# Layer 1: residual tile loads for the first two outputs of each image issued ahead of the trip that uses them

A Trainium2 kernel in raw Bass, reviewed for correctness before it was run.

## The reference

~~~python
import numpy as np
import jax
import jax.numpy as jnp
def _softmax(x, axis=-1):
    return jax.nn.softmax(x, axis=axis)
def _gelu(x):
    return jax.nn.gelu(x, approximate=True)
def _silu(x):
    return jax.nn.silu(x)
def _sigmoid(x):
    return jax.nn.sigmoid(x)
def _layernorm(x, axis=-1, eps=1e-5):
    m = jnp.mean(x, axis=axis, keepdims=True)
    v = jnp.var(x, axis=axis, keepdims=True)
    return (x - m) / jnp.sqrt(v + eps)
def _scatter_add(tgt, idx, src, axis=0):
    return tgt.at[idx].add(src)
def _segment_sum(src, seg, n):
    return jax.ops.segment_sum(src, seg, n)
kernel_name = 'mk_conv_seq_d2_conv_nchw512_3c52a3'
def setup_inputs(seed: int = 0):
    np.random.seed(seed)
    _w = jnp.asarray
    def _rec_inputs():
        import jax
        import jax.numpy as jnp
        _gk = jax.random.key(seed)
        x = -0.0002928 + 1 * jax.random.normal(jax.random.fold_in(_gk, 1), (8, 512, 32, 32), jnp.float32)
        return x
    x = _rec_inputs()
    def _L0_conv_setup():
        import jax, jax.numpy as jnp
        import numpy as np
        GROUPS = 32
        def group_norm(x, scale, bias, groups=GROUPS, eps=1e-05):
            B, C, H, W = x.shape
            xf = x.astype(jnp.float32).reshape(B, groups, C // groups, H, W)
            mean = xf.mean(axis=(2, 3, 4), keepdims=True)
            var = xf.var(axis=(2, 3, 4), keepdims=True)
            xf = (xf - mean) * jax.lax.rsqrt(var + eps)
            xf = xf.reshape(B, C, H, W)
            return (xf * scale[None, :, None, None] + bias[None, :, None, None]).astype(x.dtype)
        key = jax.random.key(seed)
        ks = jax.random.split(key, 7)
        B, C, H, W = (8, 512, 32, 32)
        x = jax.random.normal(ks[0], (B, C, H, W), dtype=jnp.float32)
        gn_scale = jnp.ones((C,), jnp.float32)
        gn_bias = jnp.zeros((C,), jnp.float32)
        qkv_w = jax.random.normal(ks[1], (3 * C, C), jnp.float32) * (1.0 / np.sqrt(C))
        qkv_b = jnp.zeros((3 * C,), jnp.float32)
        proj_w = jax.random.normal(ks[2], (C, C), jnp.float32) * (1.0 / np.sqrt(C))
        proj_b = jnp.zeros((C,), jnp.float32)
        return {'x': x, 'gn_scale': gn_scale, 'gn_bias': gn_bias, 'qkv_w': qkv_w, 'qkv_b': qkv_b, 'proj_w': proj_w, 'proj_b': proj_b}
    _L0_conv_all = _L0_conv_setup()
    _L0_conv_in = {k: v for k, v in _L0_conv_all.items() if k in ('gn_scale', 'gn_bias', 'qkv_w', 'qkv_b', 'proj_w', 'proj_b', )}
    del _L0_conv_all
    def _L1_conv_setup():
        import jax, jax.numpy as jnp
        import numpy as np
        B, C, H, W = (2, 512, 64, 64)
        DQK = C // 8
        key = jax.random.key(seed)
        ks = jax.random.split(key, 8)
        s = 0.05
        return {'x': jax.random.normal(ks[0], (B, C, H, W), jnp.float32), 'Wq': jax.random.normal(ks[1], (DQK, C), jnp.float32) * s, 'bq': jax.random.normal(ks[2], (DQK,), jnp.float32) * s, 'Wk': jax.random.normal(ks[3], (DQK, C), jnp.float32) * s, 'bk': jax.random.normal(ks[4], (DQK,), jnp.float32) * s, 'Wv': jax.random.normal(ks[5], (C, C), jnp.float32) * s, 'bv': jax.random.normal(ks[6], (C,), jnp.float32) * s, 'gamma': jax.random.normal(ks[7], (1,), jnp.float32)}
    _L1_conv_all = _L1_conv_setup()
    _L1_conv_in = {k: v for k, v in _L1_conv_all.items() if k in ('Wq', 'bq', 'Wk', 'bk', 'Wv', 'bv', 'gamma', )}
    del _L1_conv_all
    return {
        "x": x,
        "L0_conv_gn_scale": _L0_conv_in["gn_scale"],
        "L0_conv_gn_bias": _L0_conv_in["gn_bias"],
        "L0_conv_qkv_w": _L0_conv_in["qkv_w"],
        "L0_conv_qkv_b": _L0_conv_in["qkv_b"],
        "L0_conv_proj_w": _L0_conv_in["proj_w"],
        "L0_conv_proj_b": _L0_conv_in["proj_b"],
        "L1_conv_Wq": _L1_conv_in["Wq"],
        "L1_conv_bq": _L1_conv_in["bq"],
        "L1_conv_Wk": _L1_conv_in["Wk"],
        "L1_conv_bk": _L1_conv_in["bk"],
        "L1_conv_Wv": _L1_conv_in["Wv"],
        "L1_conv_bv": _L1_conv_in["bv"],
        "L1_conv_gamma": _L1_conv_in["gamma"],
    }
def reference(x, L0_conv_gn_scale, L0_conv_gn_bias, L0_conv_qkv_w, L0_conv_qkv_b, L0_conv_proj_w, L0_conv_proj_b, L1_conv_Wq, L1_conv_bq, L1_conv_Wk, L1_conv_bk, L1_conv_Wv, L1_conv_bv, L1_conv_gamma):
    import jax
    import jax.numpy as jnp
    def _L0_conv_ref(x, gn_scale, gn_bias, qkv_w, qkv_b, proj_w, proj_b):
        import jax, jax.numpy as jnp
        import numpy as np
        GROUPS = 32
        def group_norm(x, scale, bias, groups=GROUPS, eps=1e-05):
            B, C, H, W = x.shape
            xf = x.astype(jnp.float32).reshape(B, groups, C // groups, H, W)
            mean = xf.mean(axis=(2, 3, 4), keepdims=True)
            var = xf.var(axis=(2, 3, 4), keepdims=True)
            xf = (xf - mean) * jax.lax.rsqrt(var + eps)
            xf = xf.reshape(B, C, H, W)
            return (xf * scale[None, :, None, None] + bias[None, :, None, None]).astype(x.dtype)
        B, C, H, W = x.shape
        num_heads = 8
        head_dim = C // num_heads
        N = H * W
        h = group_norm(x, gn_scale, gn_bias)
        hf = h.reshape(B, C, N)
        qkv = jnp.einsum('oc,bcn->bon', qkv_w, hf) + qkv_b[None, :, None]
        q, k, v = jnp.split(qkv, 3, axis=1)
        q = q.reshape(B, num_heads, head_dim, N)
        k = k.reshape(B, num_heads, head_dim, N)
        v = v.reshape(B, num_heads, head_dim, N)
        scale = 1.0 / np.sqrt(head_dim).astype(np.float32)
        attn = jnp.einsum('bhcn,bhcm->bhnm', q * scale, k)
        attn = jax.nn.softmax(attn, axis=-1)
        out = jnp.einsum('bhnm,bhcm->bhcn', attn, v)
        out = out.reshape(B, C, N)
        out = jnp.einsum('oc,bcn->bon', proj_w, out) + proj_b[None, :, None]
        return x + out.reshape(B, C, H, W)
    def _L1_conv_ref(x, Wq, bq, Wk, bk, Wv, bv, gamma):
        import jax, jax.numpy as jnp
        import numpy as np
        B, C, H, W = (2, 512, 64, 64)
        DQK = C // 8
        b, c, h, w = x.shape
        n = h * w
        xf = x.reshape(b, c, n)
        q = jnp.einsum('dc,bcn->bnd', Wq, xf) + bq
        k = jnp.einsum('dc,bcn->bdn', Wk, xf) + bk[:, None]
        scores = jnp.einsum('bnd,bdm->bnm', q, k)
        atten = jax.nn.softmax(scores, axis=-1)
        v = jnp.einsum('dc,bcn->bdn', Wv, xf) + bv[:, None]
        res = jnp.einsum('bcj,bij->bci', v, atten)
        out = res.reshape(b, c, h, w) * gamma + x
        return out
    def _gn(v, G=32, eps=1e-5):
        B_, C_, H_, W_ = v.shape
        g = v.reshape(B_, G, C_ // G, H_, W_)
        m = jnp.mean(g, axis=(2, 3, 4), keepdims=True)
        s = jnp.var(g, axis=(2, 3, 4), keepdims=True)
        return ((g - m) / jnp.sqrt(s + eps)).reshape(v.shape)
    def _ln_c(v, eps=1e-6):
        m = jnp.mean(v, axis=1, keepdims=True)
        s = jnp.var(v, axis=1, keepdims=True)
        return (v - m) / jnp.sqrt(s + eps)
    def _ln_t(v, eps=1e-5):
        m = jnp.mean(v, axis=-1, keepdims=True)
        s = jnp.var(v, axis=-1, keepdims=True)
        return (v - m) / jnp.sqrt(s + eps)
    def _to_tokens(v):
        B_, C_, H_, W_ = v.shape
        return v.reshape(B_, C_, H_ * W_).transpose(0, 2, 1)
    def _from_tokens(t, like):
        B_, C_, H_, W_ = like.shape
        return t.transpose(0, 2, 1).reshape(B_, C_, H_, W_)
    x = _L0_conv_ref(x, L0_conv_gn_scale, L0_conv_gn_bias, L0_conv_qkv_w, L0_conv_qkv_b, L0_conv_proj_w, L0_conv_proj_b)
    x = _L1_conv_ref(x, L1_conv_Wq, L1_conv_bq, L1_conv_Wk, L1_conv_bk, L1_conv_Wv, L1_conv_bv, L1_conv_gamma)
    return x
_drawn_inputs = setup_inputs
def setup_inputs(seed=0):
    import zlib
    import numpy as np
    out = dict(_drawn_inputs(seed))
    spreads = {'L0_conv_gn_scale': (1.0, 0.2),
     'L0_conv_gn_bias': (0.0, 0.1),
     'L0_conv_qkv_b': (0.0, 0.1),
     'L0_conv_proj_b': (0.0, 0.1)}
    factors = {'L1_conv_bq': 7.372, 'L1_conv_bk': 8.0, 'L1_conv_bv': 8.0}
    for name, (base, spread) in spreads.items():
        noise = np.random.default_rng([zlib.crc32(name.encode()), seed]).standard_normal(out[name].shape)
        drawn = base * np.exp(spread * noise) if base else spread * noise
        out[name] = jnp.asarray(drawn.astype(out[name].dtype))
    for name, factor in factors.items():
        out[name] = (out[name] * factor).astype(out[name].dtype)
    return out
~~~

## The kernel before

This version passed the check below.

Parts that the change does not touch are left out, as marked.

~~~python
from contextlib import ExitStack
import concourse.bass as bass
from concourse import mybir
F32 = mybir.dt.float32
F32R = mybir.dt.float32r
I32 = mybir.dt.int32
ALU = mybir.AluOpType
ACT = mybir.ActivationFunctionType
AX_X = mybir.AxisListType.X
P = 128
B, C, N = 8, 512, 1024
KC = C // P
BANK = 512
HALVES = N // BANK
HEADS, HD = 8, 64
PAIRS = HEADS // 2
QT = N // P
KT = N // P
UNIT = 4
UQ = UNIT * P // 2
GROUP = 16
DQK = 64
EPS = 1e-5
S_BANK, T_BANK, O_BANK = 0, 4, 6
QK_ITEMS = 2 * PAIRS * HALVES
V_ITEMS = N // P
PJ_ITEMS = KC * HALVES
STEPS = HEADS * QT
UNITS = STEPS // UNIT
def layer0(nc, x, w_qkv, w_proj, gn_scale, gn_bias, b_qk, b_v, b_proj, eye, x1_dram):
    q_dram = [nc.dram_tensor(f"q_{p}_scratch", (C, N), F32, kind="Internal").ap() for p in ("hi", "lo")]
    k_dram = [nc.dram_tensor(f"k_{p}_scratch", (C, N), F32, kind="Internal").ap() for p in ("hi", "lo")]
    v_dram = nc.dram_tensor("v_scratch", (HEADS, N, HD), F32, kind="Internal").ap()
    with ExitStack() as ctx:
        def sb(name, shape, dt=F32):
            return ctx.enter_context(nc.sbuf_tensor(name, shape, dt))
        def sem(name):
            return ctx.enter_context(nc.semaphore(name))
        ps = ctx.enter_context(nc.psum_tensor("ps0", [P, 8, BANK], F32))
# ... lines 40 to 96 left out
        o_chain = sem("o_chain")
        o_done = sem("o_done")
        o_moved = [sem(f"o_moved_{i}") for i in range(2)]
        xr_in = sem("xr_in")
# ... lines 101 to 112 left out
        SPLITS = KC + 1
# ... lines 114 to 120 left out
        NEWTON = 4
        GN_LINKS = 16 + 3 * NEWTON
        with nc.Block() as block:
            @block.sync
            def _(sp):
# ... lines 126 to 146 left out
                with sp.Fori(0, B) as b:
# ... lines 148 to 152 left out
                    for i in range(QK_ITEMS):
# ... lines 154 to 159 left out
                        if i in (1, 2):
                            if i == 1:
                                for slot in range(2):
                                    sp.wait_ge(v_stored[slot], v_count)
                            load_v(i - 1, i - 1)
                        if 5 <= i < 11:
                            if i == 5:
                                for slot in range(2):
                                    sp.wait_ge(qk_stored[slot], b * 16 * QK_ITEMS + 64)
                            load_stack(slice(0, HD), 0, i - 5)
                    for n in range(6):
                        load_stack(slice(HD, P), 1, n)
                    h_count = sp.to_reg(b * SPLITS + SPLITS)
                    qk_count = sp.to_reg(b * 16 * QK_ITEMS + 16 * QK_ITEMS)
                    for slot in range(2):
                        sp.wait_ge(qk_stored[slot], qk_count)
                    sp.wait_ge(h_lo_done, h_count)
                    load_x((b + 1) % B)
# ... lines 178 to 192 left out
            def _(pool):
                def move_unit(u, slot, head_pair, e, half):
                    if slot is not None:
                        pool.wait_ge(o_done, u + 1)
                    for part in range(2):
                        for c in range(2):
                            dst = ho[part][e * HD:(e + 1) * HD, bass.ds(head_pair, 1),
                                           half * BANK + c * UQ:half * BANK + (c + 1) * UQ]
                            src = o_stage[c * HD:(c + 1) * HD, slot, part:part + 1, :]
                            pool.dma_start(dst.bitcast(F32), src.bitcast(F32)).then_inc(o_moved[slot], 16)
                pool.wait_ge(w_hi_done, 1)
                nc.gpsimd.tensor_tensor(w_parts[1][2], w_raw[2], w_parts[0][2].bitcast(F32), ALU.subtract).then_inc(wv_lo_done, 1)
# ... lines 205 to 273 left out
            def _(dve):
# ... lines 275 to 364 left out
                def unit_out(u, par, wait_stage, k_stage):
# ... lines 366 to 372 left out
                    nc.vector.tensor_tensor(o_stage[:, par, 1, :], r_bc[:, par, :], o_stage[:, par, 0, :].bitcast(F32),
                                            ALU.subtract).then_inc(o_done, 1)
                def pair_steps(s0, u0, back, pair, first, last):
                    for i in range(2 * QT):
# ... lines 377 to 391 left out
                        if last:
# ... lines 393 to 395 left out
                            if i % UNIT != 0:
                                piece = i - i // UNIT - 1
                                if piece < 2 * KC:
                                    norm_stats(b_next, piece // 2, piece % 2)
                                else:
                                    norm_chain(b_next, piece - 2 * KC)
                    if last:
                        norm_chain(b_next, 4)
                def qk_lo(b, i):
                    tile = i // 2
# ... lines 406 to 435 left out
                with dve.Fori(0, B) as b:
                    b_next = b + 1
                    for i in range(V_ITEMS):
                        dve.wait_ge(qkv_ready, b * (QK_ITEMS + V_ITEMS) + i + 1)
# ... lines 440 to 442 left out
                    for i in range(QK_ITEMS - 1):
                        if i == QK_ITEMS - 2:
                            row_max(b * STEPS, 0)
                        qk_lo(b, i)
                    for slot in range(2):
                        dve.wait_ge(v_stored[slot], b * V_ITEMS * 8 + V_ITEMS * 8)
                    over_pairs(dve, b, pair_steps)
                    unit_out(b * UNITS + UNITS - 1, 1, True, (b * UNITS + UNITS - 2) * 32)
# ... lines 451 to 462 left out
            def _(pe):
                THREE = ((0, 0), (0, 1), (1, 0))
# ... lines 465 to 486 left out
                            last = nc.tensor.transpose(ps[:, T_BANK + j, k * P:(k + 1) * P],
                                                       pr[:, t % 2, (4 * j + k) * P:(4 * j + k + 1) * P], ident[:])
                        last.then_inc(t_ready, 1)
                def sums_across(par):
                    for j in range(2):
                        last = nc.tensor.transpose(ps[:, O_BANK + par, UQ + j * P:UQ + (j + 1) * P], r_rep[:, j, :], ident[:])
                    last.then_inc(pv_ready, 1)
                def values(par, e, k_tiles):
                    for k in k_tiles:
                        for c in range(2):
                            nc.tensor.matmul(ps[c * HD:(c + 1) * HD, O_BANK + par, 0:UQ], v_sb[:, e, k, :],
                                                    pt[:, par, k, c * UQ:(c + 1) * UQ], start=(k == 0), stop=(k == KT - 1))
                def project(k, items):
                    for j in items:
                        o, half = j // 2, j % 2
                        for n, (w, h) in enumerate(THREE):
                            last = nc.tensor.matmul(ps[:, j, :], wp[w][:, k, o * P:(o + 1) * P],
                                                    ho[h][:, k, half * BANK:(half + 1) * BANK],
                                                    start=(k == 0 and n == 0), stop=(k == KC - 1 and n == 2))
                        if k == KC - 1:
                            last.then_inc(pj_ready, 1)
                        elif j == PJ_ITEMS - 1:
                            last.then_inc(pj_read, 1)
                def pair_steps(s0, u0, back, pair, first, last):
                    for i in range(2 * QT):
                        if not (last and i == 2 * QT - 1):
                            j = i + 1
                            if not (first and j == 1):
                                pe.wait_ge(exp_done, s0 + i)
                            if j % QT == 0:
                                e = (j // QT) % 2
                                h = pair * 2 + j // QT
                                pe.wait_ge(qk_loaded[e], head_loads(s0, j // QT) * 96)
                            scores(s0 + j, (j // QT) % 2, j % QT)
                        if not (first and i < UNIT):
                            k = i // UNIT - 1
                            if i % UNIT == 0:
                                pe.wait_ge(t_act, s0 + i)
                                pe.wait_ge(v_loaded[(k // 2) % 2], head_loads(s0, k // 2) * 16)
                                if not (first and k < 2):
                                    pe.wait_ge(o_done, u0 + k - 1 if first else back + k + 1)
                            values(k % 2, (k // 2) % 2, range(2 * (i % UNIT), 2 * (i % UNIT) + 2))
                            if i % UNIT == UNIT - 1:
                                pe.wait_ge(rep_done, u0 + k + 1)
                                sums_across(k % 2)
                        if last and i == 2 * QT - 1:
                            for slot in range(2):
                                pe.wait_ge(o_moved[slot], (b * UNITS + 4) * 32)
                            pe.wait_ge(exp_done, s0 + i)
                            project(0, range(0, 2))
                        pe.wait_ge(exp_done, s0 + i + 1)
                        if not (first and i == 0):
                            pe.wait_ge(t_act, s0 + i)
                            pe.wait_ge(t_dve, s0 + i)
                        if first and i == 0:
                            pe.wait_ge(qk_lo_done, b * QK_ITEMS + 14)
                        transposes(i % QT)
                        if last and i == 2 * QT - 1:
                            project(0, range(2, 4))
                        if first and i == 0:
                            queries_keys(b, QK_ITEMS - 1)
                        if first and i == UNIT - 1:
                            pe.wait_ge(qk_lo_done, b * QK_ITEMS + 16)
                def head_loads(s0, d):
                    return (s0 + 2 * QT * (d // 2)) // (2 * QT) + 1
                pe.wait_ge(wv_lo_done, 1)
                with pe.Fori(0, B) as b:
                    for i in range(V_ITEMS):
                        if i >= 4:
                            pe.wait_ge(v_done, b * V_ITEMS + i - 3)
                        for k in range(KC):
                            if i == 0:
                                pe.wait_ge(h_lo_done, b * SPLITS + k + 1)
                            if i == V_ITEMS // 2 and k == KC - 1:
                                pe.wait_ge(h_lo_done, b * SPLITS + SPLITS)
                            for n, (h, w) in enumerate(THREE):
                                last = nc.tensor.matmul(ps[:, i % 4, :], ho[h][:, k, i * P:(i + 1) * P],
                                                        wq[w][:, k, 2 * C:3 * C],
                                                        start=(k == 0 and n == 0), stop=(k == KC - 1 and n == 2))
                        last.then_inc(qkv_ready, 1)
                    pe.wait_ge(w_lo_done, 2)
                    for i in range(QK_ITEMS - 1):
                        if i == QK_ITEMS - 2:
                            pe.wait_ge(qk_lo_done, b * QK_ITEMS + 10)
                            pe.wait_ge(qk_loaded[0], (b * PAIRS + 1) * 96)
                            scores(b * STEPS, 0, 0)
                        queries_keys(b, i)
                    pe.wait_ge(w_lo_done, 3)
                    pe.wait_ge(qk_lo_done, b * QK_ITEMS + 12)
                    over_pairs(pe, b, pair_steps)
                    pe.wait_ge(o_done, b * UNITS + UNITS - 2)
                    pe.wait_ge(t_act, b * STEPS + STEPS)
                    values(1, 1, range(KT // 2))
                    pe.wait_ge(t_dve, b * STEPS + STEPS)
                    values(1, 1, range(KT // 2, KT))
                    pe.wait_ge(rep_done, b * UNITS + UNITS)
                    sums_across(1)
                    project(0, range(4, 6))
                    for slot in range(2):
                        pe.wait_ge(o_moved[slot], (b * UNITS + 4 * 2) * 32)
                    project(1, range(0, 6))
                    pe.wait_ge(o_done, b * UNITS + UNITS)
                    project(0, range(6, 8))
                    project(1, range(6, 8))
                    for k in range(2, KC):
                        for slot in range(2):
                            pe.wait_ge(o_moved[slot], (b * UNITS + 4 * (k + 1)) * 32)
                        project(k, range(PJ_ITEMS))
                    pe.wait_ge(pj_done, b * PJ_ITEMS + 1)
def layer1(nc, x1_dram, w_qk, w_v, b_qk, b_v, gamma, eye, out):
    L1_STEPS, L1_UNITS = QT, QT // UNIT
    OUTS = L1_UNITS * KC
    LAST = L1_STEPS - 1
    SPLITS = ((0, 1), (2,), (3,), ())
    with ExitStack() as ctx:
        def sb(name, shape, dt=F32):
            return ctx.enter_context(nc.sbuf_tensor(name, shape, dt))
        def sem(name):
            return ctx.enter_context(nc.semaphore(name))
        ps = ctx.enter_context(nc.psum_tensor("ps1", [P, 8, BANK], F32))
        wqk = [sb(f"wqk_{p}", [P, KC, P], F32R) for p in ("hi", "lo")]
        wv = [sb(f"wv_{p}", [P, KC, C], F32R) for p in ("hi", "lo")]
        x_sb = sb("x_sb", [P, 2, N])
        xs = [sb(f"xs_{p}", [P, KC, N], F32R) for p in ("hi", "lo")]
        q_lo = sb("q_lo", [DQK, N], F32R)
        q_st = sb("l1_q_st", [P, N], F32R)
        k_hh = sb("l1_k_hh", [P, N], F32R)
        k_ll = sb("l1_k_ll", [P, N], F32R)
        vt = [sb(f"vt_{p}", [P, KT, C], F32R) for p in ("hi", "lo")]
        v_tmp = sb("v_tmp", [P, 3, BANK])
        pt = [sb(f"l1_pt_{p}", [P, 2, KT, UNIT * P], F32R) for p in ("hi", "lo")]
        pr = sb("l1_pr", [P, 2, N])
        x_res = sb("x_res", [P, 2, BANK])
        o_sb = sb("o_sb", [P, 2, BANK])
        r_rep = sb("l1_r_rep", [P, UNIT, P])
        r_bc = sb("l1_r_bc", [P, 2, BANK])
        ident = sb("l1_ident", [P, P])
        bv_row = sb("l1_bv_row", [P, C])
        par = sb("l1_par", [P, 2])
        neg_max = sb("l1_neg_max", [P, 4])
        row_sum = sb("l1_row_sum", [P, 2, UNIT])
        r_inv = sb("l1_r_inv", [P, UNIT])
        bqk_sb, gamma_sb = par[:, 0:1], par[:, 1:2]
        raw_qk = v_tmp[:].rearrange("p a n -> p (a n)")[:, 0:KC * P].rearrange("p (k o) -> p k o", k=KC)
        first_x = pt[1][:, 1, :, :].bitcast(F32).rearrange("p t q -> p (t q)").rearrange("p (k n) -> p k n", k=KC)
        raw_v = pr[:].rearrange("p a n -> p (a n)").rearrange("p (k o) -> p k o", k=KC)
        consts_in = sem("l1_consts_in")
        wqk_in = sem("wqk_in")
        wv_in = sem("wv_in")
        first_x_in = [sem(f"first_x_in_{k}") for k in range(KC)]
        x_in = [sem(f"l1_x_in_{i}") for i in range(2)]
        w_hi_done = sem("l1_w_hi_done")
        setup_done = sem("l1_setup_done")
        x_hi_done = sem("x_hi_done")
        x_lo_done = sem("x_lo_done")
        qk_ready = sem("qk_ready")
        v_ready = sem("v_ready")
        qk_hi_done = sem("l1_qk_hi_done")
        qk_lo_done = sem("l1_qk_lo_done")
        stacked = sem("stacked")
        v_tmp_done = sem("v_tmp_done")
        v_hi_done = sem("v_hi_done")
        v_lo_done = sem("v_lo_done")
        s_ready = sem("l1_s_ready")
        max_done = sem("l1_max_done")
        exp_done = sem("l1_exp_done")
        t_ready = sem("l1_t_ready")
        t_hi = sem("t_hi")
        t_lo = sem("t_lo")
        inv_done = sem("l1_inv_done")
        rep_done = sem("l1_rep_done")
        bc_ready = sem("bc_ready")
        bc_done = sem("l1_bc_done")
        pv_ready = sem("l1_pv_ready")
        o_scaled = sem("o_scaled")
        o_done = sem("l1_o_done")
        res_in = [sem(f"res_in_{i}") for i in range(2)]
        out_stored = [sem(f"out_stored_{i}") for i in range(2)]
        with nc.Block() as block:
            @block.sync
            def _(sp):
                def load_x(b, k):
                    sp.dma_start(x_sb[:, k % 2, :], x1_dram[b, k * P:(k + 1) * P, :]).then_inc(x_in[k % 2], 16)
                def load_res(b, j):
                    half, c = j // KC, j % KC
                    sp.dma_start(x_res[:, j % 2, :], x1_dram[b, c * P:(c + 1) * P, half * BANK:(half + 1) * BANK]
                                 ).then_inc(res_in[j % 2], 16)
                sp.dma_start(raw_qk, w_qk.rearrange("(k p) o -> p k o", p=P)).then_inc(wqk_in, 16)
                for k in range(KC):
                    sp.dma_start(first_x[:, k, :], x1_dram[0, k * P:(k + 1) * P, :]).then_inc(first_x_in[k], 16)
                sp.dma_start(bqk_sb, b_qk).then_inc(consts_in, 16)
                sp.dma_start(gamma_sb, gamma.broadcast_to([P, 1])).then_inc(consts_in, 16)
                sp.dma_start(bv_row[:], b_v.broadcast_to([P, C])).then_inc(consts_in, 16)
                sp.dma_start(ident[:], eye).then_inc(consts_in, 16)
                sp.dma_start(raw_v, w_v.rearrange("(k p) o -> p k o", p=P)).then_inc(wv_in, 16)
                with sp.Fori(0, B) as b:
                    b_next = (b + 1) % B
                    for k in range(2):
                        sp.wait_ge(x_lo_done, b * KC + k + 3)
                        load_x(b_next, k)
                    for half in range(HALVES):
                        cols = slice(half * BANK, (half + 1) * BANK)
                        sp.wait_ge(qk_lo_done, b * 2 + half + 1)
                        for dst, src in ((q_st[DQK:P, cols], q_lo[:, cols]), (k_hh[0:DQK, cols], k_hh[DQK:P, cols]),
                                         (k_ll[0:DQK, cols], k_ll[DQK:P, cols])):
                            sp.dma_start(dst.bitcast(F32), src.bitcast(F32)).then_inc(stacked, 16)
                    for j in range(OUTS):
                        if j in (2, 3):
                            sp.wait_ge(x_lo_done, b * KC + KC + j - 1)
                            load_x(b_next, j)
                        if j >= 2:
                            sp.wait_ge(o_done, b * OUTS + j - 1)
                        load_res(b, j)
                    stored = sp.to_reg(b * OUTS * 8 + OUTS * 8)
                    for slot in range(2):
                        sp.wait_ge(out_stored[slot], stored)
            @block.gpsimd
            def _(pool):
                with pool.Fori(0, B) as b:
                    for j in range(OUTS):
                        half, c = j // KC, j % KC
                        pool.wait_ge(o_done, b * OUTS + j + 1)
                        pool.dma_start(out[b, c * P:(c + 1) * P, half * BANK:(half + 1) * BANK],
                                       o_sb[:, j % 2, :]).then_inc(out_stored[j % 2], 16)
                for slot in range(2):
                    pool.wait_ge(out_stored[slot], B * OUTS * 8)
            @block.scalar
            def _(act):
                def split_hi(b_next, k):
                    act.wait_ge(x_in[k % 2], (b_next - 1) * 32 + (k // 2) * 16 + 16)
                    nc.scalar.activation(xs[0][:, k, :], x_sb[:, k % 2, :], ACT.Copy).then_inc(x_hi_done, 1)
                def v_hi(b, i):
                    act.wait_ge(v_tmp_done, b * V_ITEMS + i + 1)
                    nc.scalar.activation(vt[0][:, i, :], v_tmp[:, i % 3, :], ACT.Copy).then_inc(v_hi_done, 1)
                def exp(b, t):
                    act.wait_ge(max_done, b * L1_STEPS + t + 1)
                    nc.scalar.activation(pr[:, t % 2, :],
                                         ps[:, S_BANK + 2 * (t % 2):S_BANK + 2 * (t % 2) + 2, :].rearrange("p a n -> p (a n)"),
                                         ACT.Exp, bias=neg_max[:, t % 4:t % 4 + 1], scale=1.0,
                                         accum_out=row_sum[:, t // UNIT, t % UNIT:t % UNIT + 1]).then_inc(exp_done, 1)
                def probs_hi(b, t):
                    for j in range(2):
                        act.wait_ge(t_ready, b * 2 * L1_STEPS + 2 * t + j + 1)
                        nc.scalar.activation(pt[0][:, t // UNIT, 4 * j:4 * j + 4, (t % UNIT) * P:(t % UNIT + 1) * P],
                                             ps[:, T_BANK + j, :].rearrange("p (k q) -> p k q", k=4), ACT.Copy).then_inc(t_hi, 1)
                def bc_copy(b, unit):
                    act.wait_ge(bc_ready, b * L1_UNITS + unit + 1)
                    nc.scalar.activation(r_bc[:, unit, :], ps[:, T_BANK, :], ACT.Copy).then_inc(bc_done, 1)
                act.wait_ge(wqk_in, 16)
                nc.scalar.activation(wqk[0][:], raw_qk, ACT.Copy).then_inc(w_hi_done, 1)
                for k in range(KC):
                    act.wait_ge(first_x_in[k], 16)
                    nc.scalar.activation(xs[0][:, k, :], first_x[:, k, :], ACT.Copy).then_inc(x_hi_done, 1)
                act.wait_ge(wv_in, 16)
                nc.scalar.activation(wv[0][:], raw_v, ACT.Copy).then_inc(w_hi_done, 1)
                act.wait_ge(consts_in, 64)
                with act.Fori(0, B) as b:
                    for half in range(HALVES):
                        act.wait_ge(qk_ready, b * HALVES + half + 1)
                        for dst, rows in ((q_st, slice(0, DQK)), (k_hh, slice(DQK, P))):
                            nc.scalar.activation(dst[rows, half * BANK:(half + 1) * BANK], ps[rows, half, :], ACT.Identity,
                                                 bias=bqk_sb[rows, :], scale=1.0).then_inc(qk_hi_done, 1)
                    v_hi(b, 0)
                    v_hi(b, 1)
                    v_hi(b, 2)
                    exp(b, 0)
                    for t in range(UNIT):
                        probs_hi(b, t)
                        v_hi(b, t + 3)
                        exp(b, t + 1)
                    v_hi(b, V_ITEMS - 1)
                    bc_copy(b, 0)
                    for t in range(UNIT, L1_STEPS):
                        if t < LAST:
                            exp(b, t + 1)
                        for k in SPLITS[t - UNIT]:
                            split_hi(b + 1, k)
                        probs_hi(b, t)
                    bc_copy(b, 1)
            @block.vector
            def _(dve):
                def split_lo(b, k):
                    dve.wait_ge(x_hi_done, b * KC + k + 1)
                    nc.vector.tensor_tensor(xs[1][:, k, :], x_sb[:, k % 2, :], xs[0][:, k, :].bitcast(F32),
                                            ALU.subtract).then_inc(x_lo_done, 1)
                def v_biased(b, i):
                    dve.wait_ge(v_ready, b * V_ITEMS + i + 1)
                    if i >= 3:
                        dve.wait_ge(v_lo_done, b * V_ITEMS + i - 2)
                    nc.vector.tensor_tensor(v_tmp[:, i % 3, :], ps[:, O_BANK + i % 2, :], bv_row[:],
                                            ALU.add).then_inc(v_tmp_done, 1)
                def v_lo(b, i):
                    dve.wait_ge(v_hi_done, b * V_ITEMS + i + 1)
                    nc.vector.tensor_tensor(vt[1][:, i, :], v_tmp[:, i % 3, :], vt[0][:, i, :].bitcast(F32),
                                            ALU.subtract).then_inc(v_lo_done, 1)
                def row_max(b, t):
                    dve.wait_ge(s_ready, b * L1_STEPS + t + 1)
                    nc.vector.tensor_reduce(neg_max[:, t % 4:t % 4 + 1],
                                            ps[:, S_BANK + 2 * (t % 2):S_BANK + 2 * (t % 2) + 2, :].rearrange("p a n -> p (a n)"),
                                            AX_X, ALU.max, negate=True).then_inc(max_done, 1)
                def probs_lo(b, t):
                    for j in range(2):
                        dve.wait_ge(t_hi, b * 2 * L1_STEPS + 2 * t + j + 1)
                        dst = (slice(None), t // UNIT, slice(4 * j, 4 * j + 4), slice((t % UNIT) * P, (t % UNIT + 1) * P))
                        nc.vector.tensor_tensor(pt[1][dst], ps[:, T_BANK + j, :].rearrange("p (k q) -> p k q", k=4),
                                                pt[0][dst].bitcast(F32), ALU.subtract).then_inc(t_lo, 1)
                def inverse_sums(b, unit):
                    dve.wait_ge(exp_done, b * L1_STEPS + (unit + 1) * UNIT)
                    nc.vector.reciprocal(r_inv[:], row_sum[:, unit, :]).then_inc(inv_done, 1)
                    dve.wait_ge(inv_done, b * L1_UNITS + unit + 1)
                    nc.vector.tensor_copy(r_rep[:], r_inv[:].unsqueeze(2).broadcast_to([P, UNIT, P])).then_inc(rep_done, 1)
                def output(b, j):
                    if j % KC == 0:
                        dve.wait_ge(bc_done, b * L1_UNITS + j // KC + 1)
                    dve.wait_ge(pv_ready, b * OUTS + j + 1)
                    if j >= 2:
                        dve.wait_ge(out_stored[j % 2], b * OUTS * 8 + (j // 2) * 16)
                    else:
                        dve.wait_ge(res_in[j], b * OUTS * 8 + 16)
                    nc.vector.tensor_tensor(o_sb[:, j % 2, :], ps[:, O_BANK + j % 2, :], r_bc[:, j // KC, :],
                                            ALU.mult).then_inc(o_scaled, 1)
                    if j >= 2:
                        dve.wait_ge(res_in[j % 2], b * OUTS * 8 + (j // 2) * 16 + 16)
                    dve.wait_ge(o_scaled, b * OUTS + j + 1)
                    nc.vector.scalar_tensor_tensor(o_sb[:, j % 2, :], o_sb[:, j % 2, :], gamma_sb, x_res[:, j % 2, :],
                                                   ALU.mult, ALU.add).then_inc(o_done, 1)
                dve.wait_ge(w_hi_done, 1)
                nc.vector.tensor_tensor(wqk[1][:], raw_qk, wqk[0][:].bitcast(F32), ALU.subtract).then_inc(setup_done, 1)
                for k in range(KC):
                    dve.wait_ge(x_hi_done, k + 1)
                    nc.vector.tensor_tensor(xs[1][:, k, :], first_x[:, k, :], xs[0][:, k, :].bitcast(F32),
                                            ALU.subtract).then_inc(x_lo_done, 1)
                dve.wait_ge(w_hi_done, 2)
                nc.vector.tensor_tensor(wv[1][:], raw_v, wv[0][:].bitcast(F32), ALU.subtract).then_inc(setup_done, 1)
                dve.wait_ge(consts_in, 64)
                dve.wait_ge(setup_done, 2)
                with dve.Fori(0, B) as b:
                    for half in range(HALVES):
                        cols = slice(half * BANK, (half + 1) * BANK)
                        for n, (dst, hi, rows) in enumerate(((q_lo, q_st, slice(0, DQK)), (k_ll, k_hh, slice(DQK, P)))):
                            dve.wait_ge(qk_hi_done, b * 2 * HALVES + 2 * half + n + 1)
                            last = nc.vector.scalar_tensor_tensor(dst[rows, cols], ps[rows, half, :], bqk_sb[rows, :],
                                                                  hi[rows, cols].bitcast(F32), ALU.add, ALU.subtract)
                        last.then_inc(qk_lo_done, 1)
                    v_biased(b, 0)
                    v_biased(b, 1)
                    v_lo(b, 0)
                    v_biased(b, 2)
                    v_lo(b, 1)
                    row_max(b, 0)
                    v_lo(b, 2)
                    for t in range(UNIT):
                        v_biased(b, t + 3)
                        if t == 0:
                            row_max(b, 1)
                        probs_lo(b, t)
                        if t == UNIT - 1:
                            inverse_sums(b, 0)
                        v_lo(b, t + 3)
                        if t < UNIT - 1:
                            row_max(b, t + 2)
                    v_biased(b, V_ITEMS - 1)
                    v_lo(b, V_ITEMS - 1)
                    row_max(b, UNIT + 1)
                    for t in range(UNIT, L1_STEPS):
                        if UNIT < t < LAST:
                            row_max(b, t + 1)
                        for k in SPLITS[t - UNIT]:
                            split_lo(b + 1, k)
                        if t < LAST:
                            output(b, t - UNIT)
                        probs_lo(b, t)
                    inverse_sums(b, 1)
                    for j in range(KC - 1, OUTS):
                        output(b, j)
            @block.tensor
            def _(pe):
                THREE = ((0, 0), (0, 1), (1, 0))
                def queries_keys(b, half):
                    for k in range(KC):
                        for n, (w, h) in enumerate(THREE):
                            last = nc.tensor.matmul(ps[:, half, :], wqk[w][:, k, :], xs[h][:, k, half * BANK:(half + 1) * BANK],
                                                    start=(k == 0 and n == 0), stop=(k == KC - 1 and n == 2))
                    last.then_inc(qk_ready, 1)
                def values(b, i):
                    if i >= 2:
                        pe.wait_ge(v_tmp_done, b * V_ITEMS + i - 1)
                    for k in range(KC):
                        for n, (h, w) in enumerate(THREE):
                            last = nc.tensor.matmul(ps[:, O_BANK + i % 2, :], xs[h][:, k, i * P:(i + 1) * P], wv[w][:, k, :],
                                                    start=(k == 0 and n == 0), stop=(k == KC - 1 and n == 2))
                    last.then_inc(v_ready, 1)
                def scores(b, t):
                    if t >= 2:
                        pe.wait_ge(exp_done, b * L1_STEPS + t - 1)
                    for half in range(HALVES):
                        for n, k_parts in enumerate((k_hh, k_ll)):
                            last = nc.tensor.matmul(ps[:, S_BANK + 2 * (t % 2) + half, :], q_st[:, t * P:(t + 1) * P],
                                                    k_parts[:, half * BANK:(half + 1) * BANK], start=(n == 0), stop=(n == 1))
                    last.then_inc(s_ready, 1)
                def transposes(b, t):
                    pe.wait_ge(exp_done, b * L1_STEPS + t + 1)
                    if t == UNIT:
                        pe.wait_ge(bc_done, b * L1_UNITS + 1)
                    for j in range(2):
                        if t > 0:
                            pe.wait_ge(t_lo, b * 2 * L1_STEPS + 2 * (t - 1) + j + 1)
                        for k in range(4):
                            last = nc.tensor.transpose(ps[:, T_BANK + j, k * P:(k + 1) * P],
                                                       pr[:, t % 2, (4 * j + k) * P:(4 * j + k + 1) * P], ident[:])
                        last.then_inc(t_ready, 1)
                def sums_across(b, unit):
# ... lines 899 to 903 left out
                def outputs(b, j, k_tiles):
                    unit, c = j // KC, j % KC
                    if k_tiles[0] == 0:
# ... lines 907 to 910 left out
                        if j >= 2:
                            pe.wait_ge(o_scaled, b * OUTS + j - 1)
                    for k in k_tiles:
                        if j == 0 and k == KT - 1:
# ... lines 915 to 921 left out
                with pe.Fori(0, B) as b:
# ... lines 923 to 951 left out
                    sums_across(b, 1)
                    for j in range(KC, OUTS):
                        outputs(b, j, range(KT))
                    pe.wait_ge(o_scaled, b * OUTS + OUTS - 1)
def build(nc, arrays):
    def dram_in(name):
        return nc.dram_tensor(name, arrays[name].shape, F32, kind="ExternalInput").ap()
    t = {name: dram_in(name) for name in arrays}
    out = nc.dram_tensor("out", (B, C, N), F32, kind="ExternalOutput").ap()
    x1 = nc.dram_tensor("x1_scratch", (B, C, N), F32, kind="Internal").ap()
# ... lines 962 to 992 left out
~~~

## The change

The residual tiles for outputs 0 and 1 of an image no longer wait their turn inside that image's trip. Image 0's pair is loaded before the loop. Each trip ends by loading the next image's pair as soon as the matching output slot has been stored. The sync queue then issues only tiles 2 to 7 in the middle of a trip, and the first outputs of each image find their residuals already on chip.

~~~diff
--- before.py
+++ after.py
@@ -678,8 +678,10 @@
                 sp.dma_start(gamma_sb, gamma.broadcast_to([P, 1])).then_inc(consts_in, 16)
                 sp.dma_start(bv_row[:], b_v.broadcast_to([P, C])).then_inc(consts_in, 16)
                 sp.dma_start(ident[:], eye).then_inc(consts_in, 16)
                 sp.dma_start(raw_v, w_v.rearrange("(k p) o -> p k o", p=P)).then_inc(wv_in, 16)
+                for j in range(2):
+                    load_res(0, j)
                 with sp.Fori(0, B) as b:
                     b_next = (b + 1) % B
                     for k in range(2):
                         sp.wait_ge(x_lo_done, b * KC + k + 3)
@@ -689,18 +691,18 @@
                         sp.wait_ge(qk_lo_done, b * 2 + half + 1)
                         for dst, src in ((q_st[DQK:P, cols], q_lo[:, cols]), (k_hh[0:DQK, cols], k_hh[DQK:P, cols]),
                                          (k_ll[0:DQK, cols], k_ll[DQK:P, cols])):
                             sp.dma_start(dst.bitcast(F32), src.bitcast(F32)).then_inc(stacked, 16)
-                    for j in range(OUTS):
+                    for j in range(2, OUTS):
                         if j in (2, 3):
                             sp.wait_ge(x_lo_done, b * KC + KC + j - 1)
                             load_x(b_next, j)
-                        if j >= 2:
-                            sp.wait_ge(o_done, b * OUTS + j - 1)
+                        sp.wait_ge(o_done, b * OUTS + j - 1)
                         load_res(b, j)
                     stored = sp.to_reg(b * OUTS * 8 + OUTS * 8)
                     for slot in range(2):
                         sp.wait_ge(out_stored[slot], stored)
+                        load_res(b_next, slot)
             @block.gpsimd
             def _(pool):
                 with pool.Fori(0, B) as b:
                     for j in range(OUTS):
~~~

## The check

The check is the build for the chip, then a run in the instruction-level simulator with its race detector on. The run must end, and the outputs must be finite and agree with the reference within bounds. The ways it can end:

A. it passes
B. a data race: two accesses to the same memory (SBUF, PSUM or DRAM) that nothing orders, a PSUM bank conflict among them
C. a semaphore race: a wait that different increments can meet, or an increment or clear that is not ordered with a wait and can change what the wait sees
D. deadlock or hang: instructions wait on each other for ever, whether the build finds the cycle, the simulator stops, or the run times out
E. NaN or inf turns up in an output or on the way
F. wrong values: finite, but they differ from the reference by more than the check allows
G. a read of memory that was never written or still holds another tile's data, or an access out of bounds
H. the build refuses the kernel: no space, an operand or instruction that the hardware rules do not allow, or a check of the builder such as low-precision accumulation
I. the chip stops the program with an error

## The review, before the run

Only the sync engine's program in `layer1` changes. The objects at stake are `x_res`, `res_in[0..1]`, and `o_sb`, which depends on `res_in` indirectly.

**Counts on `res_in`.** `OUTS` is 8, so each slot needs four loads per image, or 64 counts.
- Slot 0 holds 16 before the loop. Trip b adds 48 for j = 2, 4, 6, then 16 for the next image.
- Entering trip b it therefore holds `b*64 + 16`, which is what `dve.wait_ge(res_in[j], b * OUTS * 8 + 16)` asks for.
- For j = 2, 4, 6 the waits are `b*64 + 32`, `+48` and `+64`, matched by the three loads in the trip. Slot 1 is identical with odd j.
- No load is lost or doubled, and the order per slot is unchanged.

**Two loads in flight on one semaphore.** This would let partial increments satisfy a wait.
- The load for j ≥ 2 follows `sp.wait_ge(o_done, b * OUTS + j - 1)`. That count means output j-2 is finished, and output j-2 had already waited for the previous full count on that slot.
- The new tail load follows `sp.wait_ge(out_stored[slot], stored)` with `stored = b*64 + 64`. The fourth store of the slot (j = 6 or 7) is issued only after `o_done` reaches `b*8 + 7` or `b*8 + 8`. The vector engine has then consumed the slot's last load, so only one load per slot is ever open.

**Overwriting `x_res`.** The same chain covers the data. Output 6 reads `x_res[:, 0, :]`, increments `o_done`, pool stores, `out_stored[0]` fills, and only then does the sync engine load the next image's tile 0. Slot 1 follows output 7 in the same way.

**Overwriting `o_sb`.** This is the hidden dependency. For j < 2, `output` does not wait on `out_stored`. It relies on `res_in[j]` to imply that the previous image's store from that slot has finished.
- The tail load keeps this, because `load_res(b_next, slot)` sits after the wait for the same slot. `res_in[0]` no longer implies that slot 1 is stored, but output 0 writes only slot 0.
- The stores' own semaphore stays sequential for the same reason.

**Preloop loads.** `x_res` is a separate tensor. The aliases are `raw_qk` on `v_tmp`, `first_x` on `pt[1]` and `raw_v` on `pr`, and none touches it. `x1_dram[0]` is already read at this point by the `first_x` loads, so the layer boundary is relied on no more than before.

**Hang.** The preloop loads wait for nothing. The tail waits are the two that already stood there, in the same order, and the loads between them do not block. The `x_lo_done` and `o_done` waits for j ≥ 2 keep their values and order. The first outputs now have their data earlier, so no cycle is added.

**Indices and values.** `b_next = (b + 1) % B` stays in range and already indexes `x1_dram` in `load_x`. `load_res` is defined above its first use. Tile j of image `b_next` has the same rows and columns as before, so numerics are untouched.

**Least trusted place.** On the last trip `b_next` is 0, and two loads go into `x_res` that nothing waits for.
- They read `x1_dram`, which nothing writes any more, and they write a buffer that nothing reads again. No memory conflict follows inside the shown code.
- The remaining risk is the program's end. If leaving the semaphore context clears `res_in`, or the simulator objects to an open transfer, these two are exposed; the earlier version waited for every layer 1 load. An unawaited final transfer is otherwise harmless.

Chances: A 81%, B 4%, C 8%, D 2%, E 1%, F 1%, G 1%, H 1%, I 1%.

Forecast: A

## The result

The version failed with a semaphore race.

~~~text
SemaphoreRace: The program ends on core 0 but no engine of the core is ordered after these semaphore increments. Wait for each on core 0 before the program ends (a plain Pool drain also waits for Pool's own DMAs):
  semaphore $182 res_in_0: SP (I-4061) (incremented it to 528)
  semaphore $183 res_in_1: SP (I-4063) (incremented it to 528)
~~~

## The repair

A later version passed the same check. Against the failing version:

~~~diff
--- before.py
+++ after.py
@@ -696,18 +696,20 @@
                         if j in (2, 3):
                             sp.wait_ge(x_lo_done, b * KC + KC + j - 1)
                             load_x(b_next, j)
                         sp.wait_ge(o_done, b * OUTS + j - 1)
                         load_res(b, j)
                     stored = sp.to_reg(b * OUTS * 8 + OUTS * 8)
                     for slot in range(2):
                         sp.wait_ge(out_stored[slot], stored)
                         load_res(b_next, slot)
+                for slot in range(2):
+                    sp.wait_ge(res_in[slot], B * OUTS * 8 + 16)
             @block.gpsimd
             def _(pool):
                 with pool.Fori(0, B) as b:
                     for j in range(OUTS):
                         half, c = j // KC, j % KC
                         pool.wait_ge(o_done, b * OUTS + j + 1)
                         pool.dma_start(out[b, c * P:(c + 1) * P, half * BANK:(half + 1) * BANK],
                                        o_sb[:, j % 2, :]).then_inc(out_stored[j % 2], 16)
                 for slot in range(2):
~~~

## Why

The fault is the tail load in `layer1`'s sync program together with its wrapped index: `load_res(b_next, slot)` after `sp.wait_ge(out_stored[slot], stored)`, where `b_next = (b + 1) % B`. It runs in every trip, the last one included. There, `b_next` is 0 and the load prepares a trip that does not exist.

Count one slot of `res_in`, with `B = 8` and `OUTS = 8`:

- Before the loop, `load_res(0, j)` adds 16.
- Each trip adds 48 from the three middle loads of that slot and 16 from the tail load, so 64 per trip.
- After eight trips the slot stands at 16 + 8 · 64 = 528.

Now count the waits, which in the shown code are all in the vector engine's `output`. The highest for a slot is `dve.wait_ge(res_in[j % 2], b * OUTS * 8 + (j // 2) * 16 + 16)`. With b = 7 and `j // 2` = 3 it is 448 + 48 + 16 = 512. Nothing shown waits for the 16 counts between 512 and 528.

In code order, the last tail load of each slot follows the wait on that slot's stores. The sync program then ends. The gpsimd program ends with `pool.wait_ge(out_stored[slot], B * OUTS * 8)`, which covers the stores and says nothing about `res_in`. The program can therefore finish while two loads into `x_res` are open. The tool says so, naming `res_in_0` and `res_in_1`, both incremented by SP to 528.

The version before had no such excess. Its sync loop issued all eight loads of an image inside that image's trip, so a slot ended at 8 · 64 = 512, exactly the last wait.

The wrapped index alone is not the fault. `load_x(b_next, k)` wraps as well, but the scalar engine's `split_hi(b + 1, k)` waits for it in the same trip. In trip 7 its highest wait on `x_in` is 7 · 32 + 16 + 16 = 256, and a slot receives 8 · 32 = 256. The residual tiles that the tail load brings in have no consumer until the following trip.

The repair is one change of two lines after the loop: `for slot in range(2):` and `sp.wait_ge(res_in[slot], B * OUTS * 8 + 16)`. The threshold is 512 + 16 = 528, the full final count. The sync engine can pass it only when both loads have completed, so one engine is ordered after each increment before the program ends. That meets the tool's demand, and the passing run confirms it.

This cures the open transfers rather than hiding them. It does keep two useless loads of image 0. Leaving out the tail load on the last trip would avoid both the loads and the wait; not run.

No line of the repair is unrelated. The passing run keeps the preloop loads and the shortened `range(2, OUTS)` loop, so they pass the check as they stand. The runs do not settle whether the outputs of the failing version were correct; the message reports only the end of the program.

## On a chip

The outputs of this execution would probably be right, since the shown code has no later reader of `x_res` and no later writer of `x1_dram`. A transfer still open at the end could, by inference, write `x_res` or add to `res_in` after the memory or semaphore has passed to other work; the Trainium skill's page "DMA: Bandwidth & Descriptors" requires a DMA semaphore to be 0 at its first DMA use. No chip run is shown, so actual harm is not established.

## The review in hindsight

The review named the cause and chose another letter. Under its least trusted place it wrote that on the last trip "two loads go into `x_res` that nothing waits for" and that "The remaining risk is the program's end". It then dismissed this with "An unawaited final transfer is otherwise harmless" and gave C 8%. It did raise a clearing of `res_in` and an objection to an open transfer, but its argument for harmlessness rested on the data: no later reader, no later writer. It did not settle whether the increments themselves must be ordered before the program ends.

The count section had the same gap. It matched every wait with an increment and concluded "No load is lost or doubled". It never compared the final totals: 16 + 8 · 64 = 528 incremented, 512 the highest wait.

The shown code gave two hints. The gpsimd program closes with `pool.wait_ge(out_stored[slot], B * OUTS * 8)`, so this kernel drains its last stores explicitly. The other wrapped prefetch in `layer1`, `load_x(b_next, k)`, is fully awaited by `split_hi(b + 1, k)`. The new prefetch had neither a drain nor a consumer in its last trip. The rest of the review's tracing, on `o_sb`, on one open load per slot and on hangs, is consistent with the repaired version's pass.

## What to carry to other kernels

When a change moves a load one trip ahead, add up each semaphore's increments over the whole program and compare the total with the highest wait on it. A prefetch issued in the last trip can be settled by a consumer there that waits for it, a guard that leaves it out, a wait after the loop or, for Pool's own DMAs, a plain Pool drain. Data that nobody reads does not excuse the increment: the check refuses a program that ends with no engine ordered after it.
